# A change to a kernel

A Trainium2 kernel in Tile for eight cores. Each change is traced through the code before it is run; then its result is given, and at the end why.

## The inputs

From the reference program:

~~~python
kernel_name = 'mk_recurrent_d2_jaxref_r8_f25901'
~~~

The reference program's inputs, by name, type and shape, before any split over the cores:

~~~text
L0_attn_hidden_states: bfloat16 [4, 1024, 128]
L0_attn_w_q: bfloat16 [1024, 128]
L0_attn_w_k: bfloat16 [256, 128]
L0_attn_w_v: bfloat16 [256, 128]
L0_attn_w_o: bfloat16 [128, 1024]
L0_attn_w_kgen: bfloat16 [3, 128]
L0_attn_b_kgen: bfloat16 [3]
L0_attn_w_conv: bfloat16 [128, 1, 3]
L0_attn_b_conv: bfloat16 [128]
L0_ffn_Wr: bfloat16 [128, 8]
L0_ffn_br: bfloat16 [8]
L0_ffn_W1: bfloat16 [8, 128, 512]
L0_ffn_b1: bfloat16 [8, 512]
L0_ffn_W2: bfloat16 [8, 512, 128]
L0_ffn_b2: bfloat16 [8, 128]
L1_attn_Wqkv: bfloat16 [1536, 128]
L1_attn_Wo: bfloat16 [128, 512]
L1_ffn_router_w: bfloat16 [128, 16]
L1_ffn_router_b: bfloat16 [16]
L1_ffn_w1: bfloat16 [16, 128, 256]
L1_ffn_b1: bfloat16 [16, 256]
L1_ffn_w2: bfloat16 [16, 256, 128]
L1_ffn_b2: bfloat16 [16, 128]
~~~

## The kernel

This version passes the check below.

~~~python
import numpy as np
import ml_dtypes
import concourse.bass as bass
import concourse.tile as tile
from concourse import mybir
F32 = mybir.dt.float32
BF = mybir.dt.bfloat16
F16 = mybir.dt.float16
U32 = mybir.dt.uint32
AF = mybir.ActivationFunctionType
ALU = mybir.AluOpType
AX = mybir.AxisListType
ET = mybir.EngineType
RG = [list(range(8))]
NEG = -1e30
def input_shard_spec():
    return {"L0_attn_hidden_states": (("core_a", "core_b"), None, None)}
def _tables():
    eye = np.eye(128, dtype=np.float32)
    ind = (np.arange(128)[:, None] // 8 == np.arange(16)[None, :]).astype(np.float32)
    pos = np.arange(1024, dtype=np.float32)[:, None]
    div = np.exp(np.arange(0, 64, 2, dtype=np.float32) * np.float32(-np.log(10000.0) / 64))
    ang = pos * div
    pe = np.stack([np.sin(ang), np.cos(ang)], -1).reshape(1024, 64).astype(np.float32)
    peT = pe.reshape(4, 128, 2, 64).transpose(3, 0, 2, 1).reshape(64, 1024)
    pek = np.concatenate([peT, peT], 0)
    peq = np.stack([pek.reshape(128, 4, 2, 128)[:, :, hb].reshape(128, 512) / 8 for hb in range(2)])
    q = np.arange(128)
    masks = []
    for hb in range(2):
        tk = (2 * q[None, :] + np.arange(2)[:, None]).reshape(256)
        m = np.where(tk[None, :] <= 2 * q[:, None] + hb, 0.0, NEG).astype(np.float32)
        wide = np.concatenate([np.zeros((128, 768), np.float32), m], 1)
        mT = m.reshape(128, 2, 128).transpose(2, 1, 0).reshape(128, 256)
        masks.append(np.concatenate([wide, mT], 1))
    return dict(
        bfc=np.concatenate([eye, ind], 1).astype(ml_dtypes.bfloat16),
        idh=eye.astype(np.float16),
        c64=np.full((1, 8192), 64.0, np.float16),
        pek=pek.astype(np.float16),
        peq=peq.astype(np.float16),
        msk=np.stack(masks).astype(ml_dtypes.bfloat16),
    )
def kernel(tc, ins, outs):
    nc = tc.nc
    T = {k: nc.inline_tensor(v, name="tab_" + k) for k, v in _tables().items()}
    pid = nc.partition_id()
    hb = pid % 2
    r0 = (pid // 2) * 2
    with tc.sbuf_pool(name="sb", bufs=1) as sb, tc.sbuf_pool(name="wk", bufs=2) as wk, \
            tc.psum_pool(name="psS", bufs=2) as psS, tc.psum_pool(name="ps1", bufs=1) as ps1, \
            tc.tile_pool(name="dram", bufs=1, space=bass.MemoryType.DRAM) as dr:
        with nc.allow_low_precision(reason="16-bit operands for matmul"):
            _body(tc, nc, ins, outs[0], T, hb, r0, sb, wk, psS, ps1, dr)
def _body(tc, nc, ins, out, T, hb, r0, sb, wk, psS, ps1, dr):
    V, A, G, P, SP = nc.vector, nc.scalar, nc.gpsimd, nc.tensor, nc.sync
    A.preload_act_table_set("natural_log_exp_and_others")
    def S_tile(name="S", shape=(128, 1024), dt=F32):
        return psS.tile(list(shape), dt, name=name, tag="S")
    def mm(shape, dt=F32, name="mm"):
        return ps1.tile(shape, dt, name=name, tag="mm", bufs=2)
    def load(name, shape, src, eng=SP, dt=BF):
        t = sb.tile(shape, dt, name=name)
        eng.dma_start(out=t[:], in_=src)
        return t
    xs = sb.tile([128, 4, 2, 128], BF, name="xs")
    xv = ins["L0_attn_hidden_states"][0].rearrange("(Q p a) e -> p Q a e", Q=4, a=2)
    SP.dma_start(out=xs[:, 0:2], in_=xv[:, 0:2])
    A.dma_start(out=xs[:, 2:4], in_=xv[:, 2:4])
    idh = load("idh", [128, 128], T["idh"][:, :], A, F16)
    bfc = load("bfc", [128, 144], T["bfc"][:, :])
    idb = bfc[:, 0:128]
    ind = bfc[:, 128:144]
    stg = wk.tile([128, 4096], BF, name="stg", tag="E", bufs=4)
    wq_n = stg[:, 0:1024].rearrange("p (c e) -> p c e", c=8)
    A.dma_start(out=wq_n, in_=ins["L0_attn_w_q"][:, :].rearrange("(p c) e -> p c e", c=8))
    wkv_n = stg[:, 1024:1536].rearrange("p (s c e) -> p s c e", s=2, c=2)
    SP.dma_start(out=wkv_n[:, 0], in_=ins["L0_attn_w_k"][:, :].rearrange("(p c) e -> p c e", c=2))
    SP.dma_start(out=wkv_n[:, 1], in_=ins["L0_attn_w_v"][:, :].rearrange("(p c) e -> p c e", c=2))
    wconv = load("wconv", [128, 3], ins["L0_attn_w_conv"][:, :, :].rearrange("e o k -> e (o k)"), A)
    bconv = load("bconv", [128, 1], ins["L0_attn_b_conv"][:].rearrange("(e o) -> e o", o=1), A)
    wkgen = load("wkgen", [128, 3], ins["L0_attn_w_kgen"][:, :].rearrange("k e -> e k"))
    bkgen = load("bkgen", [128, 3], ins["L0_attn_b_kgen"][:].partition_broadcast(128))
    Wr = load("Wr", [128, 8], ins["L0_ffn_Wr"][:, :])
    br = load("br", [128, 8], ins["L0_ffn_br"][:].partition_broadcast(128))
    ones = sb.tile([128, 512], F16, name="ones")
    V.memset(ones[:], 1.0)
    epsb = sb.tile([128, 1], F32, name="epsb")
    V.memset(epsb[:], 1e-5)
    mhalf = sb.tile([128, 1], F32, name="mhalf")
    V.memset(mhalf[:], -0.5)
    zer = sb.tile([1, 512], F16, name="zer")
    G.memset(zer[:], 0.0)
    xnT = sb.tile([128, 1026], F16, name="xnT")
    G.memset(xnT[:, 0:1], 0.0)
    G.memset(xnT[:, 1025:1026], 0.0)
    for i in range(6):
        wu = S_tile("wu", [128, 512])
        P.matmul(wu[:], lhsT=ones[:, 0:128], rhs=ones[:], start=True, stop=True)
    def rstd_of(var, n, name):
        t = wk.tile([128, n], F32, name=name + "_l")
        A.activation(t[:], var, AF.Ln, bias=epsb[:])
        r = wk.tile([128, n], F32, name=name + "_r")
        A.activation(r[:], t[:], AF.Exp, scale=-0.5)
        return r
    xn = stg[:, 2048:3072].bitcast(F16).rearrange("p (i e) -> p i e", i=8)
    mv = wk.tile([128, 8, 2], F32, name="mv")
    rss = []
    for h in range(2):
        for i in range(4 * h, 4 * h + 4):
            st = wk.tile([128, 6], F32, name="st", bufs=4)
            V.bn_stats(out=st[:], in_=xs[:, i // 2, i % 2])
            V.bn_aggr(out=mv[:, i], in_=st[:])
        rss.append(rstd_of(mv[:, 4 * h:4 * h + 4, 1], 4, "ln0"))
    wqT = sb.tile([128, 1024], BF, name="wqT")
    wkD = sb.tile([128, 4, 2, 64], BF, name="wkD")
    wvT = sb.tile([128, 256], BF, name="wvT")
    tk = mm([128, 4, 128], BF, name="tk")
    for s in range(2):
        for c in range(2):
            P.transpose(tk[:, 2 * s + c], wkv_n[:, s, c], idb)
    for u in range(2):
        A.copy(out=wkD[:, :, u, :].rearrange("e g (m c) -> e c g m", c=2),
               in_=tk[:, 0:2].rearrange("e c (g m) -> e c g m", g=4))
    for h in range(2):
        for i in range(4 * h, 4 * h + 4):
            V.tensor_scalar(out=xn[:, i], in0=xs[:, i // 2, i % 2], scalar1=mv[:, i, 0:1],
                            scalar2=rss[h][:, i - 4 * h:i - 4 * h + 1], op0=ALU.subtract, op1=ALU.mult)
        tp = S_tile("tpx", [128, 4, 128], F16)
        for a in range(4):
            P.transpose(tp[:, a], xn[:, 4 * h + a], idh[:])
        (V.tensor_copy if h else A.copy)(
            out=xnT[:, 1 + 512 * h:513 + 512 * h].rearrange("e (Q p a) -> e Q a p", Q=2, a=2),
            in_=tp[:].rearrange("e (Q a) p -> e Q a p", Q=2))
    for c0 in range(0, 8, 4):
        tq = mm([128, 4, 128], BF, name="tq")
        for c in range(4):
            P.transpose(tq[:, c], wq_n[:, c0 + c], idb)
        A.copy(out=wqT[:].rearrange("e (p c) -> e c p", c=8)[:, c0:c0 + 4], in_=tq[:])
    A.copy(out=wvT[:].rearrange("e (p c) -> e c p", c=2), in_=tk[:, 2:4])
    wcf = sb.tile([128, 4], F32, name="wcf")
    G.tensor_copy(out=wcf[:, 0:3], in_=wconv[:])
    G.tensor_copy(out=wcf[:, 3:4], in_=bconv[:])
    dg = sb.tile([128, 3, 128], BF, name="dg")
    for j in range(3):
        G.tensor_scalar(out=dg[:, j], in0=idb, scalar1=wcf[:, j:j + 1], scalar2=None, op0=ALU.mult)
    wkr = sb.tile([128, 11], F32, name="wkr")
    G.tensor_copy(out=wkr[:, 0:3], in_=wkgen[:])
    G.tensor_copy(out=wkr[:, 3:11], in_=Wr[:])
    xown = xnT[:, 1:1025].rearrange("e (n b) -> e b n", b=2)[:, bass.ds(hb, 1), :]
    hT = sb.tile([128, 1024], F16, name="hT")
    for h in range(2):
        cp = S_tile("cp", [128, 512])
        for j in range(3):
            P.matmul(cp[:], lhsT=dg[:, j], rhs=xnT[:, 512 * h + j:512 * h + j + 512], start=(j == 0), stop=(j == 2))
        if h == 0:
            A.activation(hT[:, 0:512], cp[:], AF.Identity, bias=wcf[:, 3:4])
        else:
            V.tensor_scalar(out=hT[:, 512:1024], in0=cp[:], scalar1=wcf[:, 3:4], scalar2=None, op0=ALU.add)
    hown = hT[:].rearrange("e (n b) -> e b n", b=2)[:, bass.ds(hb, 1), :]
    cps = mm([128, 1])
    for i in range(8):
        P.matmul(cps[:], lhsT=xn[:, i], rhs=ones[:, 0:1], start=(i == 0), stop=(i == 7))
    ctxb = sb.tile([128, 128], F32, name="ctxb")
    V.tensor_scalar(out=ctxb[:], in0=cps[:].to_broadcast([128, 128]), scalar1=1.0 / 1024, scalar2=None, op0=ALU.mult)
    gps = mm([128, 11])
    P.matmul(gps[:], lhsT=ctxb[:], rhs=wkr[:], start=True, stop=True)
    dyn = sb.tile([128, 3], F32, name="dyn")
    V.tensor_tensor(out=dyn[:], in0=gps[:, 0:3], in1=bkgen[:], op=ALU.add)
    sc = sb.tile([128, 8], F32, name="sc")
    V.tensor_tensor(out=sc[:], in0=gps[:, 3:11], in1=br[:], op=ALU.add)
    A.activation(dyn[:], dyn[:], AF.Exp, scale=-1.0)
    V.tensor_scalar(out=dyn[:], in0=dyn[:], scalar1=1.0, scalar2=None, op0=ALU.add)
    V.reciprocal(out=dyn[:], in_=dyn[:])
    gt = sb.tile([128, 1], F32, name="gt")
    V.tensor_reduce(out=gt[:], in_=dyn[:], axis=AX.X, op=ALU.add)
    gsq = sb.tile([128, 1], F32, name="gsq")
    V.tensor_scalar(out=gsq[:], in0=gt[:], scalar1=gt[:], scalar2=1.0 / 72, op0=ALU.mult, op1=ALU.mult)
    gv = sb.tile([128, 1], F32, name="gv")
    V.tensor_scalar(out=gv[:], in0=gt[:], scalar1=1.0 / (3 * (16.0 + 1e-9)), scalar2=None, op0=ALU.mult)
    qT = sb.tile([128, 8, 512], F16, name="qT")
    kT = sb.tile([128, 4, 1024], F16, name="kT")
    va = sb.tile([128, 8, 256], F16, name="va")
    def qk_first():
        kp = S_tile("kp")
        for h in range(2):
            P.matmul(kp[:, 512 * h:512 * h + 512], lhsT=wkD[:, 0].rearrange("e u d -> e (u d)"),
                     rhs=hT[:, 512 * h:512 * h + 512], start=True, stop=True)
        A.copy(out=kT[:, 0], in_=kp[:])
        qp = S_tile("qp")
        for u in range(2):
            P.matmul(qp[:, 512 * u:512 * u + 512], lhsT=wqT[:, 128 * u:128 * u + 128], rhs=hown, start=True, stop=True)
        V.tensor_scalar(out=qT[:, 0:2], in0=qp[:].rearrange("p (u n) -> p u n", u=2), scalar1=gsq[:], scalar2=None, op0=ALU.mult)
    def k_piece(g, h):
        kp = mm([128, 512], name="kq")
        P.matmul(kp[:], lhsT=wkD[:, g].rearrange("e u d -> e (u d)"),
                 rhs=hT[:, 512 * h:512 * h + 512], start=True, stop=True)
        (A.copy if g == 1 else V.tensor_copy)(out=kT[:, g, 512 * h:512 * h + 512], in_=kp[:])
    def q_piece(g, u):
        qp = mm([128, 512], name="kq")
        P.matmul(qp[:], lhsT=wqT[:, 256 * g + 128 * u:256 * g + 128 * u + 128], rhs=hown, start=True, stop=True)
        V.tensor_scalar(out=qT[:, 2 * g + u], in0=qp[:], scalar1=gsq[:], scalar2=None, op0=ALU.mult)
    def v_piece(g):
        vp = mm([128, 2, 256])
        for u in range(2):
            P.matmul(vp[:, u], lhsT=hT[:, 2 * g + u::8], rhs=wvT[:], start=True, stop=True)
        V.tensor_scalar(out=va[:, 2 * g:2 * g + 2], in0=vp[:], scalar1=gv[:], scalar2=None, op0=ALU.mult)
    m8 = sb.tile([128, 8], F32, name="m8")
    V.max(out=m8[:], in_=sc[:])
    i8 = sb.tile([128, 8], U32, name="i8")
    V.max_index(out=i8[:], in_max=m8[:], in_values=sc[:])
    ex = SP.value_load(i8[0:1, 0:1], min_val=0, max_val=7)
    W1s = load("W1s", [128, 512], ins["L0_ffn_W1"][bass.ds(ex, 1)].rearrange("o h f -> (o h) f"))
    W2s = load("W2s", [128, 4, 128], ins["L0_ffn_W2"][bass.ds(ex, 1)].rearrange("o (p c) h -> (o p) c h", c=4))
    b1r = load("b1r", [1, 512], ins["L0_ffn_b1"][bass.ds(ex, 1)])
    b2r = load("b2r", [1, 128], ins["L0_ffn_b2"][bass.ds(ex, 1)])
    stg2 = wk.tile([128, 4096], BF, name="stg2", tag="E", bufs=4)
    wo_n = stg2[:, 0:1024]
    SP.dma_start(out=wo_n, in_=ins["L0_attn_w_o"][:, :])
    wo1_n = stg2[:, 1024:1536]
    SP.dma_start(out=wo1_n, in_=ins["L1_attn_Wo"][:, :])
    wl1 = stg2[:, 1536:3072].rearrange("p (c e) -> p c e", c=12)
    for hh in range(2):
        for q in range(3):
            SP.dma_start(
                out=wl1[64 * hh:64 * hh + 64, 4 * q:4 * q + 4],
                in_=ins["L1_attn_Wqkv"][:, :].rearrange("(x h s d) e -> h s d x e", h=2, s=3, d=64)[hh, q])
    pek = load("pek", [128, 1024], T["pek"][:, :], dt=F16)
    peq = load("peq", [128, 512], T["peq"][bass.ds(hb, 1)].rearrange("o d n -> (o d) n"), dt=F16)
    msk = load("msk", [128, 1280], T["msk"][bass.ds(hb, 1)].rearrange("o d n -> (o d) n"))
    rw = load("rw", [128, 16], ins["L1_ffn_router_w"][:, :])
    rb = load("rb", [1, 16], ins["L1_ffn_router_b"][:].rearrange("(o e) -> o e", o=1))
    b1n = load("b1n", [16, 256], ins["L1_ffn_b1"][:, :])
    b2n = load("b2n", [16, 128], ins["L1_ffn_b2"][:, :])
    w1 = load("w1", [128, 16, 256], ins["L1_ffn_w1"][:, :, :].rearrange("g h i -> h g i"))
    w2 = load("w2", [128, 16, 2, 128], ins["L1_ffn_w2"][:, :, :].rearrange("g (p c) h -> p g c h", c=2))
    sg = sb.tile([128, 512], F32, name="sg")
    g0s = sb.tile([128, 512], F32, name="g0s")
    hm0 = sb.tile([128, 4, 512], F16, name="hm0")
    b1s = sb.tile([128, 4], F32, name="b1s")
    xo = sb.tile([128, 4, 128], BF, name="xo")
    def silu_steps(g, s):
        def a():
            A.activation(s, g, AF.Exp, scale=-1.0)
            V.tensor_scalar(out=s, in0=s, scalar1=1e18, scalar2=None, op0=ALU.min)
        def b():
            A.activation(s, s, AF.Ln, bias=1.0)
        def c():
            A.activation(s, s, AF.Exp, scale=-1.0)
            V.tensor_tensor(out=s, in0=g, in1=s, op=ALU.mult)
        return a, b, c
    def ffn0_pieces():
        st = {}
        def bias():
            b1p = mm([128, 4])
            for c in range(4):
                P.matmul(b1p[:, c:c + 1], lhsT=b1r[:, c::4], rhs=ones[0:1, 0:1], start=True, stop=True)
            V.tensor_copy(out=b1s[:], in_=b1p[:])
        def up(c):
            fp = mm([128, 512])
            P.matmul(fp[:], lhsT=W1s[:, c::4], rhs=xown, start=True, stop=True)
            V.tensor_scalar(out=hm0[:, c], in0=fp[:], scalar1=b1s[:, c:c + 1], scalar2=0.0, op0=ALU.add, op1=ALU.max)
        def down(Q):
            if Q % 2 == 0:
                st["g"] = mm([128, 2, 128])
            gq = st["g"][:, Q % 2]
            for c in range(4):
                P.matmul(gq, lhsT=hm0[:, c, 128 * Q:128 * Q + 128], rhs=W2s[:, c], start=(c == 0), stop=False)
            P.matmul(gq, lhsT=ones[0:1, 0:128], rhs=b2r[:], start=False, stop=True)
            if Q % 2 == 1:
                V.tensor_copy(out=g0s[:, 128 * (Q - 1):128 * (Q + 1)], in_=st["g"][:].rearrange("p j e -> p (j e)"))
        return [bias] + [lambda c=c: up(c) for c in range(4)] + [lambda Q=Q: down(Q) for Q in range(4)]
    G.tensor_copy(out=xo[:], in_=xs[:].rearrange("p Q a e -> p a Q e")[:, bass.ds(hb, 1)].rearrange("p o Q e -> p (o Q) e"))
    woT = sb.tile([128, 8, 128], BF, name="woT")
    wl1T = sb.tile([128, 3, 4, 128], BF, name="wl1T")
    wo1T = sb.tile([128, 4, 128], BF, name="wo1T")
    b1T = sb.tile([128, 2, 16], F32, name="b1T")
    def late_pieces():
        def wo(c0):
            t = mm([128, 4, 128], BF, name="tw")
            for c in range(4):
                P.transpose(t[:, c], wo_n[:, 128 * (c0 + c):128 * (c0 + c) + 128], idb)
            V.tensor_copy(out=woT[:, c0:c0 + 4], in_=t[:])
        def wl(q):
            t = mm([128, 4, 128], BF, name="tw")
            for c in range(4):
                P.transpose(t[:, c], wl1[:, 4 * q + c], idb)
            if q == 0:
                V.tensor_scalar(out=wl1T[:, q], in0=t[:], scalar1=0.125, scalar2=None, op0=ALU.mult)
            else:
                V.tensor_copy(out=wl1T[:, q], in_=t[:])
        def w1o():
            t = mm([128, 4, 128], BF, name="tw")
            for c in range(4):
                P.transpose(t[:, c], wo1_n[:, 128 * c:128 * c + 128], idb)
            V.tensor_copy(out=wo1T[:], in_=t[:])
        def b1():
            t = mm([128, 2, 16], BF, name="tb")
            for c in range(2):
                P.transpose(t[:, c], b1n[:, c::2], idb[0:16, 0:16])
            V.tensor_copy(out=b1T[:], in_=t[:])
        return [lambda: wo(0), lambda: wo(4), lambda: wl(0), lambda: wl(1), lambda: wl(2), w1o, b1]
    x1 = sb.tile([128, 4, 128], F32, name="x1")
    xnj = sb.tile([128, 4, 128], F16, name="xnj")
    xp = sb.tile([128, 4, 2, 128], F16, name="xp")
    kP = sb.tile([128, 4, 1024], F16, name="kP")
    ka = sb.tile([65, 8, 1024], F16, name="ka")
    SP.dma_start(out=ka[64:65].rearrange("p h n -> p (h n)"), in_=T["c64"][:, :])
    qP = sb.tile([128, 4, 4, 128], F16, name="qP")
    qa = sb.tile([65, 4, 8, 128], F16, name="qa")
    v1 = sb.tile([128, 8, 8, 65], F16, name="v1")
    G.memset(v1[:, :, :, 64:65], 1.0)
    ceh = sb.tile([128, 4, 16], F16, name="ceh")
    ceT = sb.tile([16, 4, 128], F16, name="ceT")
    g1 = sb.tile([128, 512], F32, name="g1")
    sl = sb.tile([128, 512], F32, name="sl")
    def exchange(src, dst):
        with tc.collective(replica_groups=RG, shared_outs=[dst], sems=1) as cc:
            (recv,) = cc.sems
            inc = cc.remote_dma_broadcast_einops(dst, src, remote_sem=recv, repeat="R p f -> S p R f")
            cc.wait_inc(recv, inc, acquire=[dst])
    oTs = {}
    Es, Ws, avs, rbcs, mvs = {}, {}, {}, {}, {}
    def l0_score(n, ip):
        Q, g = n // 4, n % 4
        if ip == 0:
            Es[n] = wk.tile([128, 2, 8, 256], BF, name="E", tag="E", bufs=4)
        E = Es[n]
        S = S_tile()
        Sv = S[:].rearrange("p (h i q) -> p h i q", h=2, i=2)
        for i in range(2):
            for hh in range(2):
                P.matmul(Sv[:, hh, i], lhsT=kT[64 * hh:64 * hh + 64, g, 2 * ip + i::8],
                         rhs=qT[64 * hh:64 * hh + 64, 2 * g:2 * g + 2, 128 * Q:128 * Q + 128], start=True, stop=True)
        A.activation(E[:, :, 2 * ip:2 * ip + 2, :], Sv, AF.Exp)
    def l0_den(n):
        E = Es[n]
        dn = ps1.tile([128, 4, 16], F32, name="dn", tag="dt")
        for hh in range(2):
            for u in range(2):
                for i in range(8):
                    P.matmul(dn[:, 2 * hh + u], lhsT=E[:, hh, i, 128 * u:128 * u + 128], rhs=ind, start=(i == 0), stop=(i == 7))
        rr = wk.tile([128, 64], BF, name="rr")
        V.reciprocal(out=rr[:], in_=dn[:].rearrange("p a c -> p (a c)"))
        rbc = wk.tile([128, 4, 128], BF, name="rbc")
        G.tensor_copy(out=rbc[:].rearrange("p a (c k) -> p (a c) k", k=8), in_=rr[:, :, None].to_broadcast([128, 64, 8]))
        rbcs[n] = rbc
    def l0_weight(n):
        E = Es.pop(n)
        rbc = rbcs.pop(n)
        rt = ps1.tile([128, 4, 128], BF, name="rt", tag="dt")
        for a in range(4):
            P.transpose(rt[:, a], rbc[:, a], idb)
        W = E[:].bitcast(F16)
        rv = rt[:].rearrange("p (h a) q -> p h (a q)", h=2)[:, :, None, :].to_broadcast([128, 2, 4, 256])
        for k in range(2):
            V.tensor_tensor(out=W[:, :, 4 * k:4 * k + 4], in0=E[:, :, 4 * k:4 * k + 4], in1=rv, op=ALU.mult)
        Ws[n] = W
    def l0_av(n, half):
        Q, g = n // 4, n % 4
        if Q not in oTs:
            oTs[Q] = wk.tile([128, 8, 128], F16, name="oT")
        W = Ws[n]
        if half == 0:
            avs[n] = ps1.tile([128, 256], F32, name="av", tag="av")
        av = avs[n]
        for i in range(4 * half, 4 * half + 4):
            for hh in range(2):
                P.matmul(av[64 * hh:64 * hh + 64, :], lhsT=va[:, i, 64 * g:64 * g + 64], rhs=W[:, hh, i], start=(i == 0), stop=(i == 7))
        if half == 1:
            V.tensor_copy(out=oTs[Q][:, 2 * g:2 * g + 2].rearrange("p u q -> p (u q)"), in_=av[:])
            Ws.pop(n), avs.pop(n)
    def l0_tail(Q):
        oT = oTs.pop(Q)
        s0 = ps1.tile([128, 128], F32, name="s0", tag="av")
        for pr in range(8):
            P.matmul(s0[:], lhsT=oT[:, pr], rhs=woT[:, pr], start=(pr == 0), stop=(pr == 7))
        t = wk.tile([128, 128], F32, name="t0")
        V.tensor_tensor(out=t[:], in0=s0[:], in1=sg[:, 128 * Q:128 * Q + 128], op=ALU.mult)
        V.tensor_tensor(out=x1[:, Q], in0=t[:], in1=xo[:, Q], op=ALU.add)
        st = wk.tile([128, 6], F32, name="st", bufs=4)
        V.bn_stats(out=st[:], in_=x1[:, Q])
        mv2 = wk.tile([128, 2], F32, name="mv2")
        V.bn_aggr(out=mv2[:], in_=st[:])
        ve = wk.tile([128, 1], F32, name="ve")
        G.tensor_scalar(out=ve[:], in0=mv2[:, 1:2], scalar1=1e-5, scalar2=None, op0=ALU.add)
        rs2 = wk.tile([128, 1], F32, name="rs2")
        G.tensor_tensor(out=rs2[:], in0=ve[:], in1=mhalf[:], op=ALU.pow)
        xn2 = wk.tile([128, 128], F16, name="xn2")
        V.tensor_scalar(out=xn2[:], in0=x1[:, Q], scalar1=mv2[:, 0:1], scalar2=rs2[:], op0=ALU.subtract, op1=ALU.mult)
        mvs[Q] = xn2
    def l0_send(Q):
        xn2 = mvs.pop(Q)
        t = ps1.tile([128, 128], F16, name="tx2", tag="av")
        P.transpose(t[:], xn2[:], idh[:])
        V.tensor_copy(out=xnj[:, Q], in_=t[:])
        allx = wk.tile([128, 8, 128], F16, name="allx")
        exchange(xnj[:, Q], allx[:])
        G.tensor_copy(out=xp[:, Q], in_=allx[:, bass.ds(r0, 2), :])
    def qkv_pieces(Q):
        cols = slice(256 * Q, 256 * Q + 256)
        def k(x):
            t = mm([128, 2, 256])
            for y in range(2):
                P.matmul(t[:, y], lhsT=wl1T[:, 1, 2 * x + y], rhs=xp[:, Q].rearrange("e b k -> e (b k)"), start=True, stop=True)
            V.tensor_tensor(out=kP[:, 2 * x:2 * x + 2, cols], in0=t[:],
                            in1=pek[:, cols][:, None, :].to_broadcast([128, 2, 256]), op=ALU.add)
            if x == 1:
                for hh in range(2):
                    SP.dma_start(out=ka[0:64, hh::2, cols], in_=kP[64 * hh:64 * hh + 64, :, cols])
        def q():
            t = mm([128, 4, 128])
            for y in range(4):
                P.matmul(t[:, y], lhsT=wl1T[:, 0, y], rhs=xnj[:, Q], start=True, stop=True)
            V.tensor_tensor(out=qP[:, Q], in0=t[:],
                            in1=peq[:, 128 * Q:128 * Q + 128][:, None, :].to_broadcast([128, 4, 128]), op=ALU.add)
            for hh in range(2):
                SP.dma_start(out=qa[0:64, Q, hh::2], in_=qP[64 * hh:64 * hh + 64, Q])
        def v(b):
            t = mm([128, 8, 64])
            P.matmul(t[:], lhsT=xp[:, Q, b], rhs=wl1T[:, 2].rearrange("e x f -> e (x f)"), start=True, stop=True)
            V.tensor_copy(out=v1[:, 2 * Q + b, :, 0:64], in_=t[:])
        return [q, lambda: k(0), lambda: k(1), lambda: v(0), lambda: v(1)]
    def max_pieces(Q):
        mx = sb.tile([128, 8], F32, name="mx%d" % Q)
        nk = 256 * (Q + 1)
        def piece(h2, c0):
            n = min(512, nk - c0)
            ss = [mm([128, 512], name="s1") for hh in range(2)]
            for hh in range(2):
                P.matmul(ss[hh][:, 0:n], lhsT=qP[64 * hh:64 * hh + 64, Q, h2], rhs=kP[64 * hh:64 * hh + 64, h2, c0:c0 + n],
                         start=True, stop=True)
            for hh in range(2):
                h = 2 * h2 + hh
                s = ss[hh]
                if c0 + n == nk:
                    jk = wk.tile([128, 512], BF, name="jk")
                    V.tensor_tensor_reduce(out=jk[:, 0:n], in0=s[:, 0:n], in1=msk[:, 1024 - n:1024], scale=1.0,
                                           scalar=(mx[:, h:h + 1] if c0 else -3e38), op0=ALU.add, op1=ALU.max,
                                           accum_out=mx[:, h:h + 1])
                else:
                    V.tensor_reduce(out=mx[:, h:h + 1], in_=s[:, 0:n], axis=AX.X, op=ALU.max)
        def rows():
            mh = wk.tile([128, 8], F16, name="mh")
            V.tensor_scalar(out=mh[:], in0=mx[:], scalar1=-1.0 / 64, scalar2=None, op0=ALU.mult)
            t = mm([8, 128], F16, name="mt")
            P.transpose(t[:], mh[:], idh[:])
            mr = wk.tile([8, 128], F16, name="mr")
            V.tensor_copy(out=mr[:], in_=t[:])
            SP.dma_start(out=qa[64:65, Q], in_=mr[:])
        return [lambda h2=h2, c0=c0: piece(h2, c0) for h2 in range(4) for c0 in range(0, nk, 512)] + [rows]
    def l1_attn(Q, hooks=()):
        hooks = list(hooks)
        nb = 2 * Q + 2
        hs = max(1, 8 // nb)
        o1 = wk.tile([128, 8, 64], F16, name="o1")
        for h0 in range(0, 8, 4):
            av = ps1.tile([128, 4, 65], F32, name="av1", tag="mm" if h0 else "av", bufs=2 if h0 else 1)
            for ha in range(h0, h0 + 4, hs):
                S = S_tile()
                Sv = S[:].rearrange("p (x q) -> p x q", q=128)
                for y in range(hs):
                    h = ha + y
                    for kb in range(nb):
                        dg_ = kb >= 2 * Q
                        P.matmul(Sv[:, y * nb + kb], lhsT=ka[:, h, 128 * kb:128 * kb + 128], rhs=qa[:, Q, h],
                                 start=True, stop=not dg_)
                        if dg_:
                            P.matmul(Sv[:, y * nb + kb], lhsT=idb,
                                     rhs=msk[:, 1024 + 128 * (kb - 2 * Q):1152 + 128 * (kb - 2 * Q)], start=False, stop=True)
                E1 = wk.tile([128, 8, 128], F16, name="E1", bufs=3)
                A.activation(E1[:, 0:hs * nb], Sv[:, 0:hs * nb], AF.Exp)
                if hooks:
                    hooks.pop(0)()
                for y in range(hs):
                    h = ha + y
                    for kb in range(nb):
                        P.matmul(av[:, h - h0], lhsT=E1[:, y * nb + kb], rhs=v1[:, kb, h], start=(kb == 0), stop=(kb == nb - 1))
            rc = wk.tile([128, 4], F32, name="rc")
            V.reciprocal(out=rc[:], in_=av[:, :, 64])
            V.tensor_tensor(out=o1[:, h0:h0 + 4], in0=av[:, :, 0:64], in1=rc[:, :, None].to_broadcast([128, 4, 64]), op=ALU.mult)
        t = mm([128, 4, 128], F16, name="ot")
        for x in range(4):
            P.transpose(t[:, x], o1[:, 2 * x:2 * x + 2].rearrange("p h d -> p (h d)"), idh[:])
        oT1 = wk.tile([128, 4, 128], F16, name="oT1")
        V.tensor_copy(out=oT1[:], in_=t[:])
        s1 = sb.tile([128, 128], F32, name="s1_%d" % Q)
        sp = mm([128, 128])
        for x in range(4):
            P.matmul(sp[:], lhsT=oT1[:, x], rhs=wo1T[:, x], start=(x == 0), stop=(x == 3))
        V.tensor_copy(out=s1[:], in_=sp[:])
        return s1
    def l1_router(Q0, n):
        lg = mm([128, n, 16], name="lg")
        for j in range(n):
            P.matmul(lg[:, j], lhsT=xnj[:, Q0 + j], rhs=rw[:], start=True, stop=False)
            P.matmul(lg[:, j], lhsT=ones[0:1, 0:128], rhs=rb[:], start=False, stop=True)
        lgs = wk.tile([128, n, 16], F32, name="lgs%d" % n)
        V.tensor_copy(out=lgs[:], in_=lg[:])
        t8 = wk.tile([128, n, 8], F32, name="t8%d" % n)
        for j in range(n):
            V.max(out=t8[:, j], in_=lgs[:, j])
        ce = wk.tile([128, n, 16], F32, name="ce%d" % n)
        V.tensor_tensor(out=ce[:], in0=lgs[:], in1=t8[:, :, 0:1].to_broadcast([128, n, 16]), op=ALU.subtract)
        A.activation(ce[:], ce[:], AF.Exp)
        for j in range(n):
            V.scalar_tensor_tensor(out=ce[:, j], in0=lgs[:, j], scalar=t8[:, j, 3:4], in1=ce[:, j], op0=ALU.is_ge, op1=ALU.mult)
        sm = wk.tile([128, n], F32, name="sm%d" % n)
        V.tensor_reduce(out=sm[:], in_=ce[:], axis=AX.X, op=ALU.add)
        V.reciprocal(out=sm[:], in_=sm[:])
        V.tensor_tensor(out=ceh[:, Q0:Q0 + n], in0=ce[:], in1=sm[:, :, None].to_broadcast([128, n, 16]), op=ALU.mult)
        t = mm([16, n, 128], F16, name="ct")
        for j in range(n):
            P.transpose(t[:, j], ceh[:, Q0 + j], idh[:])
        V.tensor_copy(out=ceT[:, Q0:Q0 + n], in_=t[:])
        if n > 1:
            cd = dr.tile([16, n * 128], F16, name="cd")
            SP.dma_start(out=cd[:, :], in_=ceT[:, Q0:Q0 + n].rearrange("e j q -> e (j q)"))
            cbs = []
            for e0 in range(0, 16, 8):
                cb = wk.tile([128, 4096], F16, name="cb", tag="E", bufs=4)
                (SP if e0 == 0 else G).dma_start(out=cb[:, 0:8 * n * 128],
                                                 in_=cd[e0:e0 + 8, :].rearrange("e q -> (e q)").partition_broadcast(128))
                cbs.append(cb[:, 0:8 * n * 128].rearrange("p (e q) -> p e q", e=8))
            return cbs
        cb = sb.tile([128, 16, 128], F16, name="cb3")
        for e0 in range(0, 16, 4):
            t = mm([128, 4, 128], F16, name="cbp")
            for e in range(4):
                P.transpose(t[:, e], ceh[:, Q0, e0 + e:e0 + e + 1].to_broadcast([128, 128]), idh[:])
            V.tensor_copy(out=cb[:, e0:e0 + 4], in_=t[:])
        return cb
    def l1_ffn(cbA, cbB):
        fa = ps1.tile([128, 4, 128], F32, name="fa", tag="dt")
        P.matmul(fa[:].rearrange("p j e -> p (j e)"), lhsT=zer[0:1, 0:128], rhs=zer[0:1, 0:512], start=True, stop=False)
        for j in range(4):
            P.matmul(fa[:, j], lhsT=ceT[:, j], rhs=b2n[:], start=False, stop=False)
        xm = xnj[:].rearrange("e j p -> e (j p)")
        hgs = []
        for e in range(16):
            if e % 4 == 0 and e < 8:
                hgs.append(wk.tile([128, 4, 2, 512], F16, name="hg", tag="E", bufs=4))
            hp = S_tile("hp")
            hv = hp[:].rearrange("p (c q) -> p c q", c=2)
            hg = hgs[e // 4][:, e % 4] if e < 8 else wk.tile([128, 2, 512], F16, name="hg2", tag="hg", bufs=4)[:]
            for c in range(2):
                P.matmul(hv[:, c], lhsT=w1[:, e, c::2], rhs=xm, start=True, stop=True)
            for c in range(2):
                A.activation(hg[:, c], hv[:, c], AF.Gelu, bias=b1T[:, c, e:e + 1])
            (G if e % 2 else V).tensor_tensor(out=hg[:, :, 0:384], in0=hg[:, :, 0:384],
                                              in1=cbA[e // 8][:, e % 8][:, None, :].to_broadcast([128, 2, 384]), op=ALU.mult)
            V.tensor_tensor(out=hg[:, :, 384:512], in0=hg[:, :, 384:512],
                            in1=cbB[:, e][:, None, :].to_broadcast([128, 2, 128]), op=ALU.mult)
            for c in range(2):
                for j in range(4):
                    P.matmul(fa[:, j], lhsT=hg[:, c, 128 * j:128 * j + 128], rhs=w2[:, e, c],
                             start=False, stop=(e == 15 and c == 1 and j == 3))
        V.tensor_copy(out=g1[:], in_=fa[:].rearrange("p j e -> p (j e)"))
    def finish(Q0, n, s1s):
        x2 = sb.tile([128, n, 128], BF, name="x2_%d" % n)
        for j in range(n):
            t = wk.tile([128, 128], F32, name="t0")
            V.tensor_tensor(out=t[:], in0=s1s[j][:], in1=sl[:, 128 * (Q0 + j):128 * (Q0 + j) + 128], op=ALU.mult)
            V.tensor_tensor(out=x2[:, j], in0=t[:], in1=x1[:, Q0 + j], op=ALU.add)
        aot = wk.tile([128, 4096], BF, name="ao%d" % n, tag="E", bufs=4)
        ao = aot[:, 0:1024 * n].rearrange("p (r j e) -> p r j e", r=8, j=n)
        exchange(x2[:].rearrange("p j e -> p (j e)"), aot[:, 0:1024 * n].rearrange("p (r f) -> p r f", r=8))
        k = 0
        for b in range(4):
            for j in range(n):
                (SP if k % 2 == 0 or n > 1 else A).dma_start(
                    out=out[b, 256 * (Q0 + j):256 * (Q0 + j) + 256].rearrange("(p a) e -> p a e", a=2),
                    in_=ao[:, 2 * b:2 * b + 2, j])
                k += 1
    with tc.manual_schedule(engines={ET.Activation}):
        qk_first()
        for h in range(2):
            k_piece(1, h)
        silu0 = silu_steps(g0s[:], sg[:])
        with tc.manual_schedule(engines={ET.PE}):
            l0_score(0, 0)
            fills = [(0, f) for f in [lambda: q_piece(1, 0), lambda: q_piece(1, 1)] + [lambda g=g: v_piece(g) for g in range(4)]]
            for g in (2, 3):
                fills += [(0, f) for f in [lambda g=g: k_piece(g, 0), lambda g=g: k_piece(g, 1), lambda g=g: q_piece(g, 0), lambda g=g: q_piece(g, 1)]]
            fills += [(2, f) for f in ffn0_pieces()]
            fills += [(3, f) for f in late_pieces()]
            for Q in (0, 1):
                fills += [(4 * Q + 9, f) for f in qkv_pieces(Q)]
                fills += [(4 * Q + 10, f) for f in max_pieces(Q)]
            for n in range(18):
                for k in range(4):
                    t = 4 * n + k + 1
                    if t < 64:
                        l0_score(t // 4, t % 4)
                    if k == 0 and 1 <= n <= 16:
                        l0_den(n - 1)
                    if k == 3 and 1 <= n <= 16:
                        l0_weight(n - 1)
                    if k in (1, 2) and n >= 2:
                        l0_av(n - 2, k - 1)
                    if k == 3 and n >= 5 and n % 4 == 1:
                        l0_tail((n - 5) // 4)
                    if k == 3 and n >= 6 and n % 4 == 2:
                        l0_send((n - 6) // 4)
                    if (n, k) in ((4, 2), (5, 0), (5, 2)):
                        silu0[{(4, 2): 0, (5, 0): 1, (5, 2): 2}[n, k]]()
                    m = 3 if n == 0 else 2 if n == 1 else 1
                    while m and fills and fills[0][0] <= n:
                        fills.pop(0)[1]()
                        m -= 1
            assert not fills, len(fills)
        for f in qkv_pieces(2) + max_pieces(2):
            f()
        l0_send(3)
        s1s = [l1_attn(0)]
        cbA = l1_router(0, 3)
        s1s.append(l1_attn(1))
        s1s.append(l1_attn(2))
        cbB = l1_router(3, 1)
        for f in qkv_pieces(3) + max_pieces(3):
            f()
        l1_ffn(cbA, cbB)
        s1s.append(l1_attn(3, silu_steps(g1[:], sl[:])))
        finish(0, 3, s1s)
        finish(3, 1, s1s[3:])
~~~

## The check

Each version is built for the chip and then run in the instruction-level simulator with its race detector on. The run must end, and the outputs must be finite and agree with the reference within bounds. A version can fail by a data race, a semaphore race, a deadlock, NaN or inf, wrong values, a read of memory that it has not written, or a refusal by the build. The simulator fills memory that was never written with NaN and refuses most reads of bytes that still belong to an earlier tile. Tile gives a tile its slot at its first write; tiles of one tag take their slots in the order in which the code first writes them, while other ready work may be reordered; a deadlock over slots is found when the kernel is built. The race detector takes semaphore waits and drains, with what follows from them, as order. Queue order serves between TensorE's matmuls and transposes, except in the row-tile case below; on another engine it does not order a compute instruction's write after an earlier compute instruction's read, whatever the distance. It also counts as data races, when nothing orders them, two engines on one PSUM bank and 32-partition quadrant, reads included; two matmuls from different row tiles of one tiling mode into one bank and quadrant; and two Pool instructions in which different Q7 cores both read or both write the same 16 partitions, the cores being counted from each operand's start partition. A wait on an engine's compute instruction covers its earlier compute instructions. Most reads of SBUF or PSUM bytes last written under another tensor's name are refused, padding included.

## Change 1, to the kernel above

~~~diff
--- before.py
+++ after.py
@@ -335,7 +335,7 @@
         A.activation(E[:, :, 2 * ip:2 * ip + 2, :], Sv, AF.Exp)
     def l0_den(n):
         E = Es[n]
-        dn = ps1.tile([128, 4, 16], F32, name="dn", tag="dt")
+        dn = ps1.tile([128, 4, 16], F32, name="dn", tag="da")
         for hh in range(2):
             for u in range(2):
                 for i in range(8):
@@ -348,7 +348,7 @@
     def l0_weight(n):
         E = Es.pop(n)
         rbc = rbcs.pop(n)
-        rt = ps1.tile([128, 4, 128], BF, name="rt", tag="dt")
+        rt = ps1.tile([128, 4, 128], BF, name="rt", tag="rt")
         for a in range(4):
             P.transpose(rt[:, a], rbc[:, a], idb)
         W = E[:].bitcast(F16)
@@ -362,7 +362,7 @@
             oTs[Q] = wk.tile([128, 8, 128], F16, name="oT")
         W = Ws[n]
         if half == 0:
-            avs[n] = ps1.tile([128, 256], F32, name="av", tag="av")
+            avs[n] = ps1.tile([128, 256], F32, name="av", tag="da")
         av = avs[n]
         for i in range(4 * half, 4 * half + 4):
             for hh in range(2):
@@ -372,7 +372,7 @@
             Ws.pop(n), avs.pop(n)
     def l0_tail(Q):
         oT = oTs.pop(Q)
-        s0 = ps1.tile([128, 128], F32, name="s0", tag="av")
+        s0 = mm([128, 128], name="s0")
         for pr in range(8):
             P.matmul(s0[:], lhsT=oT[:, pr], rhs=woT[:, pr], start=(pr == 0), stop=(pr == 7))
         t = wk.tile([128, 128], F32, name="t0")
@@ -391,7 +391,7 @@
         mvs[Q] = xn2
     def l0_send(Q):
         xn2 = mvs.pop(Q)
-        t = ps1.tile([128, 128], F16, name="tx2", tag="av")
+        t = mm([128, 128], F16, name="tx2")
         P.transpose(t[:], xn2[:], idh[:])
         V.tensor_copy(out=xnj[:, Q], in_=t[:])
         allx = wk.tile([128, 8, 128], F16, name="allx")
@@ -455,7 +455,7 @@
         hs = max(1, 8 // nb)
         o1 = wk.tile([128, 8, 64], F16, name="o1")
         for h0 in range(0, 8, 4):
-            av = ps1.tile([128, 4, 65], F32, name="av1", tag="mm" if h0 else "av", bufs=2 if h0 else 1)
+            av = ps1.tile([128, 4, 65], F32, name="av1", tag="mm" if h0 else "da", bufs=2 if h0 else 1)
             for ha in range(h0, h0 + 4, hs):
                 S = S_tile()
                 Sv = S[:].rearrange("p (x q) -> p x q", q=128)
@@ -531,7 +531,7 @@
             V.tensor_copy(out=cb[:, e0:e0 + 4], in_=t[:])
         return cb
     def l1_ffn(cbA, cbB):
-        fa = ps1.tile([128, 4, 128], F32, name="fa", tag="dt")
+        fa = ps1.tile([128, 4, 128], F32, name="fa", tag="rt")
         P.matmul(fa[:].rearrange("p j e -> p (j e)"), lhsT=zer[0:1, 0:128], rhs=zer[0:1, 0:512], start=True, stop=False)
         for j in range(4):
             P.matmul(fa[:, j], lhsT=ceT[:, j], rhs=b2n[:], start=False, stop=False)
@@ -583,7 +583,7 @@
             for g in (2, 3):
                 fills += [(0, f) for f in [lambda g=g: k_piece(g, 0), lambda g=g: k_piece(g, 1), lambda g=g: q_piece(g, 0), lambda g=g: q_piece(g, 1)]]
             fills += [(2, f) for f in ffn0_pieces()]
-            fills += [(3, f) for f in late_pieces()]
+            fills += [(2, f) for f in late_pieces()]
             for Q in (0, 1):
                 fills += [(4 * Q + 9, f) for f in qkv_pieces(Q)]
                 fills += [(4 * Q + 10, f) for f in max_pieces(Q)]
@@ -596,18 +596,19 @@
                         l0_den(n - 1)
                     if k == 3 and 1 <= n <= 16:
                         l0_weight(n - 1)
-                    if k in (1, 2) and n >= 2:
-                        l0_av(n - 2, k - 1)
-                    if k == 3 and n >= 5 and n % 4 == 1:
-                        l0_tail((n - 5) // 4)
-                    if k == 3 and n >= 6 and n % 4 == 2:
-                        l0_send((n - 6) // 4)
+                    if k in (2, 3) and n >= 2:
+                        l0_av(n - 2, k - 2)
+                    if k == 1 and n >= 6 and n % 4 == 2:
+                        l0_tail((n - 6) // 4)
+                    if k == 1 and n >= 7 and n % 4 == 3:
+                        l0_send((n - 7) // 4)
                     if (n, k) in ((4, 2), (5, 0), (5, 2)):
                         silu0[{(4, 2): 0, (5, 0): 1, (5, 2): 2}[n, k]]()
-                    m = 3 if n == 0 else 2 if n == 1 else 1
+                    m = 3 if n == 0 else 2 if n == 1 else 0 if k == 0 else 1
                     while m and fills and fills[0][0] <= n:
                         fills.pop(0)[1]()
                         m -= 1
+            l0_tail(3)
             assert not fills, len(fills)
         for f in qkv_pieces(2) + max_pieces(2):
             f()
~~~

### Trace

1. Hunks, in order.
 - `dn`: tag "dt" to "da" in `ps1`, one bank.
 - `rt`: tag "dt" to "rt", one bank.
 - L0 `av`: tag "av" to "da".
 - `s0` in `l0_tail`: tag "av" to "mm" (2 bufs).
 - `tx2` in `l0_send`: tag "av" to "mm".
 - `av1` with `h0 == 0`: tag "av" to "da".
 - `fa`: tag "dt" to "rt".
 - `late_pieces` gate: 3 to 2.
 - Loop: `l0_av` halves move from k = 1, 2 to k = 2, 3. `l0_tail` moves to k = 1 of n = 6, 10, 14. `l0_send` moves to k = 1 of n = 7, 11, 15. The fill quota `m` becomes 0 at k = 0 for n >= 2.
 - `l0_tail(3)` is added after the loop.

2. PSUM space. `S` holds 128 x 1024 fp32, 4 KiB per partition, so two banks times two bufs make 4. "mm" takes 2, "da" 1 and "rt" 1, which totals 8. No tile keeps tag "dt" or "av", so the eight banks are exactly filled.

3. Can "da" lock up? At n, k=0 `l0_den(n - 1)` writes `dn`, which `V.reciprocal` reads. At k=2 `av(n-2)` takes the slot, and the copy after half 1 at k=3 ends it; `dn(n)` follows at n+1, k=0. First trips: n=1 has `dn(0)`, n=2 has `dn(1)` then `av(0)`. Middle: n=9 has `dn(8)` then `av(7)`. Last: n=16 has `dn(15)` then `av(14)`, n=17 only `av(15)`. `av(n-2)` needs `Ws[n-2]`, made by `l0_weight` at n-1, k=3, which needs `rbc`, not the "da" bank. No tile is held across another's first write, so there is no cycle here.

4. E slots. `E(n+1)` is first written through t = 4(n+1) at n, k=3, before the new `l0_av(n-2, 1)` in the same trip. With `stg2` alive, does E3 at n=2, k=3 wait on E0? Its `A.activation` then waits for `av(0)` half 1, which PE issues right after the score matmuls of t=12. Those matmuls need only an S slot, and the next score, t=13, comes after the half. PE reaches the release without needing the blocked activation.

5. Tail and send. `oTs[0]` is complete at n=5, k=3 (`av(3)` half 1), and `l0_tail(0)` runs at n=6, k=1. `l0_send(0)` at n=7 pops `mvs[0]`; `qkv_pieces(0)` is gated at 9. For Q=1 these are 10, 11 and 13. Q=2 sends at n=15, before the unlooped `qkv_pieces(2)`. `l0_tail(3)` follows `av(15)` at n=17, and `l0_send(3)` follows it. Every `mvs` entry exists when popped.

6. Fill schedule with the new quota. Gate 0 holds 2 + 4 + 8 = 14 pieces. At n=0, m=3 over four k pops 12. At n=1, k=0, m=2 pops the last 2; the head is then gated at 2, so nothing more goes at n=1. The nine `ffn0_pieces` are `bias`, `up(0..3)`, `down(0..3)`.
 - n=2: k=1 `bias`, k=2 `up(0)`, k=3 `up(1)`.
 - n=3: k=1 `up(2)`, k=2 `up(3)`, k=3 `down(0)`.
 - n=4: k=1 `down(1)`, k=2 `down(2)`, k=3 `down(3)`.

7. Does `silu0` still find its input? The unchanged line is `if (n, k) in ((4, 2), (5, 0), (5, 2)):`, and it precedes the `while m and fills` loop in each trip. Step `a` does `A.activation(s, g, AF.Exp, scale=-1.0)` with `g = g0s[:]`, all 512 columns. `g0s` is written only in `down` when `Q % 2 == 1`: `g0s[:, 128 * (Q - 1):128 * (Q + 1)]`. Hence `down(1)` fills columns 0:256 at (4, 1), and `down(3)` fills 256:512 at (4, 3). Step `a` at (4, 2) is traced between them.

8. Under the former quota (one per k) n=2 gave `bias` and `up(0..2)`, n=3 gave `up(3)` and `down(0..2)`, and (4, 0) gave `down(3)`, ahead of (4, 2). The removed quota at k=0 is what moves `down(3)` behind the read.

9. Can anything reorder the write ahead of the read? Tile draws dependencies from the order of tracing: a read traced before the write gives the later `V.tensor_copy` a wait on the activation, not the reverse. Columns 256:512 of `g0s` have no other writer: `g0s = sb.tile([128, 512], F32, name="g0s")` has no memset or load, and its name is its own tag with one buffer. So the activation must read 1 KiB per partition that this kernel never wrote. The NaN fill would pass through Exp into `sg[:, 256:512]`.

10. Remaining places. `late_pieces` run at n=5 (`wo(0)`, `wo(4)`, `wl(0)`), n=6 (`wl(1)`, `wl(2)`, `w1o`) and n=7 (`b1`). `woT` is therefore complete before `l0_tail(0)` at (6, 1). The fills of Q=0 number 10: 3, 3, 3, 1 over n=9..12. Those of Q=1 likewise end at n=16, so `assert not fills` holds. `fa` takes "rt" after the last `rt` is read by the multiply in `l0_weight(15)`, so its slot comes free. `st["g"]` is held from (3, 3) to (4, 1) and from (4, 2) to (4, 3), with no other "mm" tile written between, so its two buffers suffice.

11. Weighing. The tag changes and the moved attention steps close. One fault is certain on every schedule: `silu0` step `a` at (4, 2) consumes half of `g0s` before `down(3)` has written it. It is a read of never-written SBUF; NaN in `sg` would be its consequence, so the read is met first. The forecast is failure by an unwritten read.

Verdict before the run: it reads memory that it has not written, or goes out of bounds (chance of passing: 3 in 100).

### Result

The version read memory that it had not written, or went out of bounds.

~~~text
concourse.bass_interp.WorkerFailure: Worker process crashed during simulation: 1 (exit code 1), 2 (exit code 1), 3 (exit code 1), 4 (exit code 1), 5 (exit code 1), 6 (exit code 1), 7 (exit code 1), 8 (exit code 1)
Worker 1 raised RuntimeError: Attempt to read data for sbuf tensor g0s_337 (id: 67) accessed memory that's partially uninitialized
(The other workers' errors are in this exception's `raised`, and on stderr.)
~~~

## Trying a fix

Step 7 found this fault: `g0s_337` is `g0s`, and its partially uninitialized part is columns 256:512, read by step `a` at (4, 2) before `down(3)` at (4, 3). The steps must start later, yet finish before `l0_tail(0)` at (6, 1); this leaves the new fill quota alone.

~~~diff
--- before.py
+++ after.py
@@ -603,6 +603,6 @@
                     if k == 1 and n >= 7 and n % 4 == 3:
                         l0_send((n - 7) // 4)
-                    if (n, k) in ((4, 2), (5, 0), (5, 2)):
-                        silu0[{(4, 2): 0, (5, 0): 1, (5, 2): 2}[n, k]]()
+                    if (n, k) in ((5, 0), (5, 2), (6, 0)):
+                        silu0[{(5, 0): 0, (5, 2): 1, (6, 0): 2}[n, k]]()
                     m = 3 if n == 0 else 2 if n == 1 else 0 if k == 0 else 1
                     while m and fills and fills[0][0] <= n:
~~~

At (5, 0) both copies into `g0s` are traced, so step `a` waits for complete data, and step `c` at (6, 0) still precedes the first `sg` read at (6, 1). The new risk is a PE wait: the "mm" slot of `s0` is freed only after step `c`. The Activation work before that step needs only matmuls already ahead of the tail, so no cycle forms. The bank total stays eight; a fault hidden in the moved attention steps is the remaining doubt. Chance of passing: 90 in 100.

The patched version passed the check.

The pass confirms that step `a` now finds `g0s` complete; the patched version was not run on a chip. The patch cures the fault, giving up slack before `l0_tail(0)`. "The steps must start later" is too strong: restoring the piece at k = 0 would put `down(3)` at (4, 0), at the cost of part of the change. "the first `sg` read at (6, 1)" is false: the silu steps read `sg` themselves before `l0_tail(0)`.

## Why change 1 failed

The rule, from the code and the message: a read traced before its producer takes the bytes as they were before. The passing kernel popped a piece at k = 0 too, so `down(3)` ran at (4, 0), which protected the read.

A chip would be harmed too: the program order itself gives the activation stale bytes, so `sg[:, 256:512]` is built from the wrong input (not run on a chip).

The trace in hindsight. Steps 6 to 9 decided it; the piece counts, (4, 2), (4, 3) and the unwritten columns 256:512 recount correctly.

Step 4 is false in one place: PE issues `av(0)` half 1 "right after the score matmuls of t=12". At (2, 3) `l0_weight(1)` stands between, with four transposes into `rt`. They do not need E3's activation, so no cycle follows.

Step 9's NaN in `sg[:, 256:512]` was not seen, since the run stopped at the read, and its path through `op0=ALU.min` was not examined.

The pass of the patched version, which keeps the tag changes, moved steps and quota, settles the doubts about "da", E slots and fills for the check, taken together; no run tested one of them alone.

To carry over. When a change alters how many queued pieces are issued per trip, recount the trip at which each producer lands and compare it with every consumer pinned to a fixed (n, k), including the order of the two within a trip.
